# A change to a kernel

A Trainium2 kernel in Tile for eight cores. Each change is traced through the code before it is run; then its result is given, and at the end why.

## The inputs

From the reference program:

~~~python
kernel_name = 'mk_macaron_d1_jaxref_r8_beb9ea'
_drawn_inputs = setup_float32
def setup_float32(seed: int=0):
    np.random.seed(seed)
    _w = jnp.asarray
    def _L0_attn_setup():
        import jax, jax.numpy as jnp
        import numpy as np
        D_MODEL = 128
        N_HEAD = 16
        HEAD_DIM = D_MODEL // N_HEAD
        EPS = 1e-06
        B, T = (4, 128)
        def _eml(x, agg, eps=EPS):
            return jnp.log(jnp.abs(x) + eps) - jnp.log(agg + eps)
        def _split_heads(t):
            b, s, _ = t.shape
            return t.reshape(b, s, N_HEAD, HEAD_DIM).transpose(0, 2, 1, 3)
        key = jax.random.key(0)
        k0, k1, k2, k3 = jax.random.split(key, 4)
        x = jax.random.normal(k0, (B, T, D_MODEL), dtype=jnp.float32)
        bound = 0.1 / np.sqrt(D_MODEL)
        w_qkv = jax.random.uniform(k1, (3 * D_MODEL, D_MODEL), jnp.float32, -bound, bound)
        w_ky = jax.random.uniform(k2, (D_MODEL, D_MODEL), jnp.float32, -bound, bound)
        w_proj = jax.random.uniform(k3, (D_MODEL, D_MODEL), jnp.float32, -bound, bound)
        return {'x': x, 'w_qkv': w_qkv, 'w_ky': w_ky, 'w_proj': w_proj}
    _L0_attn_in = _L0_attn_setup()
    def _L0_ffn_setup():
        import jax, jax.numpy as jnp
        import numpy as np
        S, N, D, F, E = (256, 8, 128, 512, 8)
        STD = 0.02
        key = jax.random.key(0)
        ks = jax.random.split(key, 5)
        x = jax.random.normal(ks[0], (S, N, D), dtype=jnp.float32)
        Wg = jax.random.normal(ks[1], (E, D), dtype=jnp.float32) * STD
        W1 = jax.random.normal(ks[2], (E, F, D), dtype=jnp.float32) * STD
        b1 = jnp.zeros((E, F), dtype=jnp.float32)
        W2 = jax.random.normal(ks[3], (E, D, F), dtype=jnp.float32) * STD
        b2 = jnp.zeros((E, D), dtype=jnp.float32)
        return {'x': x, 'Wg': Wg, 'W1': W1, 'b1': b1, 'W2': W2, 'b2': b2}
    _L0_ffn_in = _L0_ffn_setup()
    _d = {'L0_attn_x': _L0_attn_in['x'], 'L0_attn_w_qkv': _L0_attn_in['w_qkv'], 'L0_attn_w_ky': _L0_attn_in['w_ky'], 'L0_attn_w_proj': _L0_attn_in['w_proj'], 'L0_ffn_Wg': _L0_ffn_in['Wg'], 'L0_ffn_W1': _L0_ffn_in['W1'], 'L0_ffn_b1': _L0_ffn_in['b1'], 'L0_ffn_W2': _L0_ffn_in['W2'], 'L0_ffn_b2': _L0_ffn_in['b2']}
    _x0 = _d['L0_attn_x']
    _d['L0_attn_x'] = jax.random.normal(jax.random.fold_in(jax.random.key(0), 1), (4, 512, 128), dtype=_x0.dtype)
    del _x0
    return _d
def setup_float32(seed=0):
    import zlib
    import numpy as np
    out = dict(_drawn_inputs(seed))
    spreads = {'L0_ffn_b1': (0.0, 0.8), 'L0_ffn_b2': (0.0, 0.457)}
    factors = {'L0_attn_w_qkv': 8.0,
     'L0_attn_w_ky': 8.0,
     'L0_attn_w_proj': 8.0,
     'L0_ffn_Wg': 2.965,
     'L0_ffn_W1': 5.925,
     'L0_ffn_W2': 5.367}
    for name, (base, spread) in spreads.items():
        noise = np.random.default_rng([zlib.crc32(name.encode()), seed]).standard_normal(out[name].shape)
        drawn = base * np.exp(spread * noise) if base else spread * noise
        out[name] = jnp.asarray(drawn.astype(out[name].dtype))
    for name, factor in factors.items():
        out[name] = (out[name] * factor).astype(out[name].dtype)
    return out
def setup_inputs():
    return {k: jnp.asarray(v).astype(jnp.bfloat16) for k, v in setup_float32(0).items()}
~~~

## The kernel

This version passes the check below. Parts that the changes do not touch are left out, as marked.

~~~python
import math
from concourse import mybir, bass
from concourse.libnrt import get_dma_mask_from_physical, logical_to_physical_core_id, PhysicalAddress
AF = mybir.ActivationFunctionType
ALU = mybir.AluOpType
AX = mybir.AxisListType
PSUM = bass.MemoryType.PSUM
BF = mybir.dt.bfloat16
F16 = mybir.dt.float16
F32 = mybir.dt.float32
I32 = mybir.dt.int32
# ... lines 12 to 19 stand in the diff
        "L0_attn_w_ky": ("hbm", None),
        "L0_ffn_W1": (("core_a", "core_b", "hbm"), None, None),
        "L0_ffn_W2": (("core_a", "core_b", "hbm"), None, None),
    }
def phys(arm, r):
    lg = arm.logical - arm.logical % 8 + r
    return logical_to_physical_core_id(lg % 128, arm.node_id_4, trn_type="TRN2")
def peer(arm, r):
    ph = phys(arm, r)
    pa = PhysicalAddress.from_phys(ph)
    return dict(pid=pa.pnc, routing_id=arm.pa.rid, dma_engine_mask=get_dma_mask_from_physical(arm.pa.phys, ph))
def incs(arm, srcs):
    return sum(bin(get_dma_mask_from_physical(phys(arm, s), arm.pa.phys)).count("1") for s in srcs)
ORDER = """
PQ0 Q0 PY0 PK.0 KYa KYb LY.000 K.0 PY1 EX.000 LY.001 KY1 V EX.001 LY.002 VA LY.011 CLIP.000 EX.002 CUM CLIP.001 MASK.000 EX.011
# ... lines 35 to 40 left out
ABS.110 LN.102 PV.100 ABS.111 LN.110 PV.102 NA LN.111 PV.110 PV.111 NB
# ... lines 42 to 45 left out
def kernel(tc, ins, outs):
    nc = tc.nc
    with tc.sbuf_pool(name="cst", bufs=1) as cst, tc.sbuf_pool(name="wk", bufs=2) as wk, \
            tc.sbuf_pool(name="eb", bufs=6) as eb, tc.sbuf_pool(name="gb", bufs=4) as gbp, \
            tc.tile_pool(name="ps", bufs=3, space=PSUM) as pp, tc.tile_pool(name="ps1", bufs=1, space=PSUM) as pp1, \
            tc.manual_schedule(engines={ET.PE, ET.Activation, ET.DVE, ET.Pool, ET.SP}):
        body(tc, nc, ins, outs, cst, wk, eb, gbp, pp, pp1)
def body(tc, nc, ins, outs, cst, wk, eb, gbp, pp, pp1):
    x = ins["L0_attn_x"]
    out = outs[0]
    ve, ac, te, gp = nc.vector, nc.scalar, nc.tensor, nc.gpsimd
    def big():
        return pp.tile([128, 2, 512], F32, name="big")
    def bank(n):
        return pp1.tile([128, 512], F32, name=n)
    W1 = cst.tile([128, 8, 512], BF, name="W1")
    W2 = cst.tile([128, 8, 512], BF, name="W2")
    xall = cst.tile([128, 2, 256], BF, name="xall")
    oall = cst.tile([128, 2, 2, 64], BF, name="oall")
    every = cst.tile([128, 8, 256], BF, name="every")
    w1n = cst.tile([128, 4, 128], BF, name="w1n")
    nc.sync.dma_start(out=w1n[:], in_=ins["L0_ffn_W1"][0].rearrange("(f c) d -> f c d", c=4))
    xb = cst.tile([128, 2, 128], BF, name="xb")
    nc.scalar.dma_start(out=xb[:], in_=x[0].rearrange("(p t) d -> p t d", t=2))
    ac.preload_act_table_set("natural_log_exp_and_others")
    wgn = cst.tile([8, 128], BF, name="wgn")
    nc.sync.dma_start(out=wgn[:], in_=ins["L0_ffn_Wg"][:, :])
# ... lines 73 to 79 stand in the diff
    dif = cst.tile([128, 128], F32, name="dif")
    gp.iota(dif[:], pattern=[[1, 128]], base=0, channel_multiplier=-1, allow_small_or_imprecise_dtypes=True)
    ones = cst.tile([128, 256], BF, name="ones")
    ve.memset(ones[:], 1.0)
# ... lines 84 to 95 stand in the diff
    def bank(n):
        return pp1.tile([128, 512], F32, name=n)
    ve.memset(b1z[:], 0.0)
    for i in range(2):
        nc.sync.dma_start(out=b1z[32 * i:32 * i + 8, :], in_=ins["L0_ffn_b1"][:, :])
    indf = cst.tile([128, 8], F32, name="indf")
    for i in range(4):
        gp.iota(indf[32 * i:32 * i + 32], pattern=[[1, 8]], base=0, channel_multiplier=-1, allow_small_or_imprecise_dtypes=True)
    iota8 = cst.tile([128, 8], F32, name="iota8")
    gp.iota(iota8[:], pattern=[[1, 8]], base=0, channel_multiplier=0, allow_small_or_imprecise_dtypes=True)
    iof = cst.tile([128, 8 * C2], F32, name="iof")
    gp.iota(iof[:], pattern=[[1, 8 * C2]], base=0, channel_multiplier=0, allow_small_or_imprecise_dtypes=True)
# ... lines 108 to 122 stand in the diff
    ve.tensor_scalar(out=identf[:], in0=dif[:], scalar1=0.0, scalar2=None, op0=ALU.is_equal)
    stri = cst.tile([128, 128], BF, name="stri")
    ve.tensor_scalar(out=stri[:], in0=dif[:], scalar1=0.0, scalar2=None, op0=ALU.is_gt)
    ind = cst.tile([128, 8, C2], BF, name="ind")
    ve.tensor_scalar(out=ind[:], in0=indf[:].unsqueeze(2).to_broadcast([128, 8, C2]), scalar1=0.0, scalar2=None, op0=ALU.is_equal)
    base = {}
    for c in (C1, C2):
        base[c] = cst.tile([128, 2, 8], BF, name="base%d" % c)
        ve.tensor_scalar(out=base[c][:], in0=iota8[:].unsqueeze(1).to_broadcast([128, 2, 8]), scalar1=c / 128.0, scalar2=None, op0=ALU.mult)
    io16 = cst.tile([128, 8 * C2], F16, name="io16")
    id16 = cst.tile([128, 128], F16, name="id16")
    utri = cst.tile([128, 128], BF, name="utri")
    cmf = cst.tile([128, 128], F32, name="cmf")
    cmc = cst.tile([128, 128], I32, name="cmc")
    cmi = cst.tile([128, 512], I32, name="cmi")
    cm2 = cst.tile([128, 384], I32, name="cm2")
    def transposes(v, srcs, idn=ident, w=128):
        for i, s in enumerate(srcs):
            te.transpose(out=v[0:s.shape[1], i * w:i * w + s.shape[0]], in_=s, identity=idn[0:s.shape[0], 0:s.shape[0]])
    def warm(o, n, rhs):
        for _ in range(n):
            te.matmul(o, lhsT=ident[:], rhs=rhs, start=True, stop=True, skip_group_check=True)
    def bigbf():
        return big()[:].rearrange("p a b -> p (a b)").bitcast(BF)
    def ln_stats(src):
        mv = wk.tile([128, 2, 2], F32, name="mv")
        st = wk.tile([128, 2, 6], F32, name="st")
        for t in range(2):
            ve.bn_stats(out=st[:, t, :], in_=src[:, t, :])
        for t in range(2):
            ve.bn_aggr(out=mv[:, t, :], in_=st[:, t, :])
        rs = wk.tile([128, 2], F32, name="rs")
        ac.activation(out=rs[:], in_=mv[:, :, 1], func=AF.Ln, bias=epsc[:])
        ac.activation(out=rs[:], in_=rs[:], func=AF.Exp, scale=-0.5)
        return mv, rs
    nc.sync.dma_start(out=wpn[:], in_=ins["L0_attn_w_proj"][:, :])
    def fill(n, h=None):
        o = bank("b")[:, 0:128] if h is None else h[:, 0, 384:512]
        for _ in range(n):
            te.matmul(o, lhsT=ident[:], rhs=ones[:, 0:128], start=h is None, stop=True, skip_group_check=True)
    fill(15)
    v, va1 = bigbf(), bigbf()
    transposes(v, [w1n[:, c, :] for c in range(2)])
    transposes(va1, [w1n[:, c, :] for c in range(2, 4)])
    xT0 = cst.tile([128, 256], F32, name="xT0")
    v2 = bigbf()
    transposes(v2, [xb[:, t, :] for t in range(2)])
# ... lines 170 to 174 left out
    ve.tensor_scalar(out=wgf[:], in0=wgn[:], scalar1=-1.0 / 128, scalar2=0.0, op0=ALU.mult, op1=ALU.add, accum_out=wgm[:])
    ac.activation(out=w1t[:, 0:256], in_=v[:, 0:256], func=AF.Copy)
    ve.tensor_copy(out=w1t[:, 256:512], in_=va1[:, 0:256])
    inc1 = cc.remote_dma_broadcast_einops(W1[:], w1t[:], remote_sem=cc.sems[0], repeat="R p f -> S p R f")
    ve.tensor_scalar(out=wgf[:], in0=wgn[:], scalar1=wgm[:], scalar2=None, op0=ALU.add)
    ac.activation(out=xT0[:], in_=v2[:, 0:256], func=AF.Copy)
    gp.memset(cmi[:], 0x7fffffff)
    gp.memset(cm2[:], 0x7fffffff)
    zer = cst.tile([128, 128], BF, name="zer")
    gp.memset(zer[:], 0.0)
    wpad = cst.tile([128, 3, 8, 32], BF, name="wpad")
    va = cst.tile([128, 4, 8, 9], BF, name="va")
    fill(6)
    wgp = bank("a")
    te.transpose(out=wgp[:, 0:8], in_=wgf[:], identity=identf[0:8, 0:8])
    fill(4)
    st0 = wk.tile([128, 2, 6], F32, name="st")
    ve.bn_stats(out=st0[:, 0, :], in_=xb[:, 0, :])
    ve.tensor_copy(out=wgt[:], in_=wgp[:, 0:8])
    ve.bn_stats(out=st0[:, 1, :], in_=xb[:, 1, :])
    mv0 = wk.tile([128, 2, 2], F32, name="mv")
    for t in range(2):
        ve.bn_aggr(out=mv0[:, t, :], in_=st0[:, t, :])
    ve.tensor_scalar(out=utri[:], in0=dif[:], scalar1=0.0, scalar2=None, op0=ALU.is_ge)
    ve.tensor_scalar(out=id16[:], in0=dif[:], scalar1=0.0, scalar2=None, op0=ALU.is_equal)
    ve.tensor_scalar(out=cmf[:], in0=utri[:], scalar1=-1.0, scalar2=None, op0=ALU.mult)
    ve.tensor_copy(out=io16[:], in_=iof[:])
    wgs = cst.tile([128, 2, 8], BF, name="wgs")
    ve.tensor_copy(out=wgs[:, 0, :], in_=wgt[:])
    ve.tensor_copy(out=cmc[:], in_=cmf[:])
    rs0 = wk.tile([128, 2], F32, name="rs")
    ac.activation(out=rs0[:], in_=mv0[:, :, 1], func=AF.Ln, bias=epsc[:])
    ac.activation(out=rs0[:], in_=rs0[:], func=AF.Exp, scale=-0.5)
    stats1 = (mv0, rs0)
    if True:
        def w2_transposes():
            v = bigbf()
            transposes(v, [w2n[:].rearrange("d (f c) -> d c f", c=4)[:, c, :] for c in range(4)])
            ac.activation(out=w2t[:], in_=v[:, 0:512], func=AF.Copy)
        def w2_broadcast():
            return cc.remote_dma_broadcast_einops(W2[:], w2t[:], remote_sem=cc.sems[1], repeat="R p f -> S p R f")
        def bias1(h, j, C):
            for c in range(4):
                for i in range(2):
                    r = slice(32 * i, 32 * i + 32)
                    te.matmul(h[:, i, c * C:(c + 1) * C], lhsT=b1z[r, :].rearrange("p (f c) -> p c f", c=4)[:, c, :], rhs=ind[r, 2 * j + i, 0:C],
                              start=(c == 0), stop=False, skip_group_check=True)
        def pre_bias(C):
            hs = [big(), big()]
            for j in range(2):
                bias1(hs[j], j, C)
            return hs
        def logits(xTt, C):
            lg, rk = bank("a"), bank("b")
            for t in range(2):
                te.matmul(lg[:, t * 8:t * 8 + 8], lhsT=xTt(t), rhs=wgt[:], start=(t == 0), stop=True, skip_group_check=True)
            te.matmul(rk[:, 0:16], lhsT=ones[:, 0:128], rhs=base[C][:].rearrange("p a b -> p (a b)"), start=True, stop=False, skip_group_check=True)
            return lg, rk
        def moe(src, xTt, dst, first, stats, hs, lr=None, make_src=None):
            C = C1 if first else C2
            NS = 8 * C
            H = NS // 2
            incw2 = None
            if first:
                lr = logits(xTt, C)
# ... lines 240 to 242 left out
            if not first:
                lz = wk.tile([128, 16], F32, name="lz")
                ac.activation(out=lz[:], in_=lg[:, 0:16], func=AF.Copy)
            mx = wk.tile([128, 2, 8], F32, name="mx")
            ix = wk.tile([128, 2, 8], U32, name="ix")
            oh = wk.tile([128, 2, 8], BF, name="oh")
            xn = wk.tile([128, 2, 128], BF, name="xn")
            def norm(t, eng):
                eng.tensor_scalar(out=xn[:, t, :], in0=src[:, t, :], scalar1=mv[:, t, 0:1], scalar2=rs[:, t:t + 1], op0=ALU.subtract, op1=ALU.mult)
            if first:
                mv, rs = stats
                hs = [big()]
                bias1(hs[0], 0, C)
                fill(6, hs[0])
            else:
                fill(7, hs[0])
            for t in range(2):
                ve.max(out=mx[:, t, :], in_=lg[:, t * 8:t * 8 + 8])
            for t in range(2):
                ve.max_index(out=ix[:, t, :], in_max=mx[:, t, :], in_values=lg[:, t * 8:t * 8 + 8])
            ve.tensor_tensor(out=oh[:], in0=iota8[:].unsqueeze(1).to_broadcast([128, 2, 8]), in1=ix[:, :, 0:1].to_broadcast([128, 2, 8]), op=ALU.is_equal)
            z = wk.tile([128, 2, 8], F32, name="zl")
            sl = wk.tile([128, 2], F32, name="sl")
# ... lines 266 to 268 left out
            def zops(eng):
                if not first:
                    for t in range(2):
                        gp.tensor_scalar(out=z[:, t, :], in0=lz[:, t * 8:t * 8 + 8], scalar1=mx[:, t, 0:1], scalar2=rs[:, t:t + 1], op0=ALU.subtract, op1=ALU.mult)
                    zf = z[:].rearrange("p a b -> p (a b)")
                    gp.tensor_tensor(out=zf, in0=etile[:], in1=zf, op=ALU.pow)
                    return
                for t in range(2):
                    eng.tensor_scalar(out=z[:, t, :], in0=lz[:, t * 8:t * 8 + 8], scalar1=mx[:, t, 0:1], scalar2=rs[:, t:t + 1], op0=ALU.subtract, op1=ALU.mult)
                ac.activation(out=z[:], in_=z[:], func=AF.Exp)
                ac.preload_act_table_set("gelu_and_others")
            def slots():
                for t in range(2):
                    ve.scalar_tensor_tensor(out=jk[:, t, :], in0=rk[:, t * 8:t * 8 + 8], scalar=1.0, in1=oh[:, t, :], op0=ALU.mult, op1=ALU.mult, accum_out=sl[:, t:t + 1])
            def place(i):
                for t in range(2):
                    ve.tensor_scalar(out=P[:, t, i * H:(i + 1) * H], in0=io16[:, i * H:(i + 1) * H], scalar1=sl[:, t:t + 1], scalar2=None, op0=ALU.is_equal)
            if first:
                norm(0, gp)
# ... lines 288 to 294 stand in the diff
                pid = nc.sync.partition_id()
# ... lines 296 to 302 stand in the diff
                make_src()
            te.matmul(rk[:, 0:8], lhsT=stri[:], rhs=oh[:, 0, :], start=False, stop=False, skip_group_check=True)
            te.matmul(rk[:, 8:16], lhsT=ones[:, 0:128], rhs=oh[:, 0, :], start=False, stop=False, skip_group_check=True)
            te.matmul(rk[:, 8:16], lhsT=stri[:], rhs=oh[:, 1, :], start=False, stop=False, skip_group_check=True)
            for t in range(2):
                te.matmul(rk[:, 16:24], lhsT=ones[:, 0:128], rhs=oh[:, t, :], start=False, stop=True, skip_group_check=True)
            if first:
                hs.append(big())
                bias1(hs[1], 1, C)
                fill(7, hs[0])
            else:
                fill(11, hs[0])
# ... lines 315 to 330 stand in the diff
                mv = wk.tile([128, 2, 2], F32, name="mv")
                st = wk.tile([128, 2, 6], F32, name="st")
                for t in range(2):
                    ve.bn_stats(out=st[:, t, :], in_=src[:, t, :])
# ... lines 335 to 351 stand in the diff
            X = lambda i: xdp[0] if i == 0 else xdp[1][:, 0, :]
            for i in range(2):
                for t in range(2):
                    te.matmul(X(i)[:, 0:H], lhsT=xn[:, t, :], rhs=P[:, t, i * H:(i + 1) * H], start=(t == 0), stop=(t == 1))
            xd = wk.tile([128, 2, H], BF, name="xd")
            for i in range(2):
                for q in range(2):
                    o, w = xd[:, i, q * 2 * C:(q + 1) * 2 * C], X(i)[:, q * 2 * C:(q + 1) * 2 * C]
                    if i == 0 or not first:
                        ve.tensor_copy(out=o, in_=w)
                    else:
                        ac.activation(out=o, in_=w, func=AF.Copy)
            xdf = xd[:].rearrange("p a b -> p (a b)")
            if first:
                gp.memset(wpad[:].rearrange("p a b c -> p (a b c)"), 0.0)
                gp.memset(va[:].rearrange("p a b c -> p (a b c)"), 1.0)
                cc.wait_inc(cc.sems[0], inc1, acquire=[W1[:]])
                cc.wait_inc(cc.sems[1], incw2, acquire=[W2[:]])
            gs = []
            def mat1(j):
                if j >= 2:
                    hs.append(big())
                    bias1(hs[j], j, C)
                for i in range(2):
                    e = 2 * j + i
                    for c in range(4):
                        te.matmul(hs[j][:, i, c * C:(c + 1) * C], lhsT=W1[:, e, c * 128:(c + 1) * 128], rhs=xdf[:, e * C:(e + 1) * C],
                                  start=False, stop=(c == 3), skip_group_check=True)
                g = gbp.tile([128, 2, 4 * C], BF, name="g")
                if j == 3:
                    for i in range(2):
                        ac.activation(out=g[:, i, :], in_=hs[j][:, i, 0:4 * C], func=AF.Gelu)
# ... lines 384 to 417 stand in the diff
            ve.reciprocal(out=pr[:], in_=pr[:])
            mat1(1)
            mat1(2)
            mat1(3)
            rv = nc.values_load(ci[0:1, 0:1], engines=(ET.PE, ET.Activation, ET.DVE), min_val=0, max_val=256)
            def copy(on_ve, o, i):
                if on_ve:
# ... lines 425 to 455 stand in the diff
                ohf = wk.tile([128, 2, 8], F32, name="ohf")
                ve.tensor_copy(out=ohf[:], in_=oh[:])
                vo = bigbf()
                transposes(vo, [oh[:, t, :] for t in range(2)])
                ohT = wk.tile([8, 256], BF, name="ohT")
                ve.tensor_copy(out=ohT[:], in_=vo[0:8, 0:256])
                vx = bigbf()
                xm = wk.tile([128, 2, 8, 128], BF, name="xm")
                for t in range(2):
                    for e in range(8):
                        ve.tensor_scalar(out=xm[:, t, e, :], in0=xn[:, t, :], scalar1=ohf[:, t, e:e + 1], scalar2=None, op0=ALU.mult)
                transposes(vx, [xm[:, t, e, :] for e in range(8) for t in range(2)])
                xmT = wk.tile([128, 8, 256], BF, name="xmT")
                ve.tensor_copy(out=xmT[:].rearrange("p a b -> p (a b)"), in_=vx[:, 0:2048])
                h = big()
                for c in range(4):
                    o = h[:, c // 2, (c % 2) * 256:(c % 2) * 256 + 256]
                    te.matmul(o, lhsT=b1z[0:8, :].rearrange("p (f c) -> p c f", c=4)[:, c, :], rhs=ohT[:], start=(c % 2 == 0), stop=False, skip_group_check=True)
                    for e in range(8):
                        te.matmul(o, lhsT=W1[:, e, c * 128:(c + 1) * 128], rhs=xmT[:, e, :], start=False, stop=(e == 7), skip_group_check=True)
                g = gbp.tile([128, 4, 256], BF, name="gd", bufs=1)
                ac.activation(out=g[:].rearrange("p a b -> p (a b)"), in_=h[:].rearrange("p a b -> p (a b)"), func=AF.Gelu)
                if first:
                    ac.preload_act_table_set("natural_log_exp_and_others")
                bs = bank("a")
                acc = wk.tile([128, 2, 128], F32, name="acc")
                for t in range(2):
                    te.matmul(bs[:, t * 128:(t + 1) * 128], lhsT=ohT[:, t * 128:(t + 1) * 128], rhs=b2z[:], start=(t == 0), stop=True, skip_group_check=True)
                ve.tensor_copy(out=acc[:].rearrange("p a b -> p (a b)"), in_=bs[:, 0:256])
                for t in range(2):
                    y = big()
                    for c in range(4):
                        for k in range(2):
                            te.matmul(y[:, k, :], lhsT=g[:, c, t * 128:(t + 1) * 128], rhs=W2[:, 4 * k:4 * k + 4, c * 128:(c + 1) * 128],
                                      start=(c == 0), stop=(c == 3))
                    for e in range(8):
                        ve.scalar_tensor_tensor(out=acc[:, t, :], in0=y[:, e // 4, (e % 4) * 128:(e % 4) * 128 + 128], scalar=ohf[:, t, e:e + 1],
                                                in1=acc[:, t, :], op0=ALU.mult, op1=ALU.add)
                    ve.scalar_tensor_tensor(out=dst[:, t, :], in0=acc[:, t, :], scalar=pr[:, t:t + 1], in1=src[:, t, :], op0=ALU.mult, op1=ALU.add)
        x1 = cst.tile([128, 2, 128], F32, name="x1")
        moe(xb, lambda t: xT0[:, t * 128:(t + 1) * 128], x1, True, stats1, None)
        v = bigbf()
        transposes(v, [wqn[:, i, :] for i in range(4)])
        wv = cst.tile([128, 64], BF, name="wv")
        for i, j in ((0, 0), (3, 2), (1, 1)):
            ac.activation(out=wpad[:, j, :, 0:8], in_=v[:, i * 128:i * 128 + 64].rearrange("p (h j) -> p h j", j=8), func=AF.Copy)
        v2 = bigbf()
        transposes(v2, [wpn[:]])
        wpt = cst.tile([128, 128], BF, name="wpt")
        mv = wk.tile([128, 2, 2], F32, name="mv")
        st = wk.tile([128, 2, 6], F32, name="st")
        rs = wk.tile([128, 2], F32, name="rs")
        xn = wk.tile([128, 2, 128], BF, name="xn")
        xnT = cst.tile([128, 256], BF, name="xnT")
        xnTr = xnT[:].rearrange("d (p t) -> d t p", t=2)
        for t in range(2):
            ve.bn_stats(out=st[:, t, :], in_=x1[:, t, :])
            ve.bn_aggr(out=mv[:, t, :], in_=st[:, t, :])
            ac.activation(out=rs[:, t:t + 1], in_=mv[:, t, 1:2], func=AF.Ln, bias=epsc[:])
            ac.activation(out=rs[:, t:t + 1], in_=rs[:, t:t + 1], func=AF.Exp, scale=-0.5)
        for t in range(2):
            ve.tensor_scalar(out=xn[:, t, :], in0=x1[:, t, :], scalar1=mv[:, t, 0:1], scalar2=rs[:, t:t + 1], op0=ALU.subtract, op1=ALU.mult)
        fill(16)
        v0, v1 = bank("a")[:].bitcast(BF), bigbf()
        transposes(v0, [xn[:, 0, :]])
        ac.activation(out=xnTr[:, 0, :], in_=v0[:, 0:128], func=AF.Copy)
        transposes(v1, [xn[:, 1, :]])
        ve.tensor_copy(out=xnTr[:, 1, :], in_=v1[:, 0:128])
        for arm in tc.SwitchCoreId([ET.Pool], n=512):
            r = arm.logical % 8
            for d in (r ^ 1, r):
                cc.remote_dma(xall[:, r & 1, :], xnT[:], remote_sem=cc.sems[2], **peer(arm, d))
            cc.wait_inc(cc.sems[2], incs(arm, (r, r ^ 1)), acquire=[xall[:]])
        ac.activation(out=wv[:], in_=v[:, 256:320], func=AF.Copy)
        ac.activation(out=wpt[:], in_=v2[:, 0:128], func=AF.Copy)
        v = big()
        x1T = cst.tile([128, 256], F32, name="x1T")
        for t in range(2):
            te.transpose(out=v[:, 0, t * 128:(t + 1) * 128], in_=x1[:, t, :], identity=identf[:])
        ac.activation(out=x1T[:], in_=v[:, 0, 0:256], func=AF.Copy)
        ve.tensor_tensor(out=wgs[:, 1, :], in0=wgt[:], in1=wgs[:, 0, :], op=ALU.subtract)
        for o in (cmi[:, 0:128], cm2[:, 0:128], cm2[:, 256:384]):
            ve.tensor_tensor(out=o, in0=o, in1=cmc[:], op=ALU.bitwise_and)
        wpp = bank("b")
        wps = cst.tile([128, 2, 8], BF, name="wps")
        for i in range(2):
            te.matmul(wpp[:, 0:8], lhsT=wpn[:], rhs=wgs[:, i, :], start=(i == 0), stop=(i == 1))
        ve.tensor_copy(out=wps[:, 0, :], in_=wpp[:, 0:8])
        ve.tensor_tensor(out=wps[:, 1, :], in0=wpp[:, 0:8], in1=wps[:, 0, :], op=ALU.subtract)
        xa = xall[:].rearrange("p a b -> p (a b)")
        scale = 1.0 / math.sqrt(8.0)
# ... lines 547 to 549 left out
        def proj(o, j, s):
            te.matmul(o, lhsT=wpad[:, j, 4 * s:4 * s + 4, :].rearrange("p a b -> p (a b)"), rhs=xa, start=True, stop=True)
# ... lines 552 to 561 left out
        R = {}
        def key(c):
            return '%d%d%d' % c
        def scores(c, lhs, rhs):
            s, pr, kk = c
            p = big()
            for kt, col, n in KT[kk]:
                for m in range(2):
                    hh = 2 * pr + m
                    te.matmul(p[:, m, col:col + n], lhsT=lhs[32 * hh:32 * hh + 32, s, kt * 128:(kt + 1) * 128],
                              rhs=rhs[32 * hh:32 * hh + 32, s, kt * 128:512], start=(col == 0), stop=True, skip_group_check=True)
            return p
        def diag(t, kk):
            if kk < 2:
                gp.affine_select(out=t[:, :, 0:128], in_=t[:, :, 0:128], compare_op=ALU.is_ge, fill=0.0, base=0,
                                 pattern=[[0, 2], [1, 128]], channel_multiplier=-1)
            else:
                dv = t[:].rearrange("p m (b c) -> p m b c", b=2)[:, :, :, 0:128]
                gp.affine_select(out=dv, in_=dv, compare_op=ALU.is_ge, fill=0.0, base=0,
                                 pattern=[[0, 2], [0, 2], [1, 128]], channel_multiplier=-1)
# ... lines 582 to 589 left out
        def t_EX(c):
            n = WD[c[2]]
            R['e', c] = e = eb.tile([128, 2, 512], BF, name="e")
            ac.activation(out=e[:, :, 0:n], in_=R['ly', c][:, :, 0:n], func=AF.Exp)
# ... lines 594 to 610 left out
        def spread(eng, s, qt, h, n):
            eng.tensor_copy(out=cbx[:, s, qt, h], in_=c1[:, s, qt, h].unsqueeze(3).to_broadcast([128, 4, n, 32]))
        def t_CA(g):
            s, pr = g
            h = slice(2 * pr, 2 * pr + 2)
            recips(s, h)
            spread(ve, s, slice(0, 4), h, 2)
        def t_CA1():
            recips(1, slice(0, 4))
        def t_CX1():
            spread(gp, 1, slice(0, 4), slice(0, 4), 4)
        def spread_t(s, h, rows):
            R['ct', s] = ct = bank("a")
            for qt in range(4):
                te.matmul(ct[rows, qt * 128:(qt + 1) * 128], lhsT=cbx[:, s, qt, h, :].rearrange("p a b -> p (a b)"),
                          rhs=ident[:], start=(qt == 0), stop=True, skip_group_check=True)
        def t_CT(g):
            s, pr = g
            spread_t(s, slice(2 * pr, 2 * pr + 2), slice(64 * pr, 64 * pr + 64))
        def t_CT1():
            spread_t(1, slice(0, 4), slice(0, 128))
        def t_CB(g):
            s, pr = g
            h = slice(64 * pr, 64 * pr + 64)
            ve.tensor_tensor(out=qc[h, s, :], in0=qT[h, s, :], in1=R['ct', s][h, :], op=ALU.mult)
        def t_CB1():
            ve.tensor_tensor(out=qc[:, 1, :], in0=qT[:, 1, :], in1=R['ct', 1][:, :], op=ALU.mult)
        def t_Z(c):
            R['zp', c] = scores(c, kT, qc)
        def t_ABS(c):
# ... lines 641 to 644 left out
            if key(c) in ABS_ACT:
                ac.activation(out=z[:, :, 0:n], in_=zp[:, :, 0:n], func=AF.Abs)
            else:
                msk = (cmi[:, 0:n] if kk < 2 else cm2[:]).unsqueeze(1).to_broadcast([128, 2, n])
# ... lines 649 to 651 left out
        def t_LN(c):
            n = WD[c[2]]
            R['w', c] = w = gbp.tile([128, 2, 512], BF, name="w")
            ac.activation(out=w[:, :, 0:n], in_=R['z', c][:, :, 0:n], func=AF.Ln, bias=1.0)
        def t_PV(c):
            s, pr, kk = c
            for m, kt, qt, col in blocks(c):
                h = 4 * s + 2 * pr + m
                first = False
                if h < 6:
                    o = R['av'][:, qt * 72 + h * 9:qt * 72 + h * 9 + 9]
                else:
                    if 'av2' not in R:
                        R['av2'] = bank("a")
                        first = True
                    o = R['av2'][:, qt * 18 + m * 9:qt * 18 + m * 9 + 9]
                te.matmul(o, lhsT=R['w', c][:, m, col:col + 128], rhs=va[:, kt, h, :], start=first, stop=(kk == 2), skip_group_check=True)
        def evac(n, o, i):
            if n in EVAC_ACT:
                ac.activation(out=o, in_=i, func=AF.Copy)
            else:
                ve.tensor_copy(out=o, in_=i)
        def t_PQ0():
            R['pq0'] = bank("a")
            proj(R['pq0'][:], 0, 0)
        def t_PY0():
            R['py0'] = bank("b")
            proj(R['py0'][:], 2, 0)
        def t_Q0():
            ac.activation(out=qT[:, 0, :], in_=R['pq0'][:], func=AF.Copy, scale=scale)
# ... lines 682 to 685 left out
        def t_PQ1():
            R['pq1'] = big()
            proj(R['pq1'][:, 0, :], 0, 1)
        def t_PY1():
            R['py1'] = big()
            proj(R['py1'][:, 0, :], 2, 1)
        def t_Q1():
            if 'Q1' in EVAC_ACT:
                ac.activation(out=qT[:, 1, :], in_=R['pq1'][:, 0, :], func=AF.Copy, scale=scale)
            else:
                ve.tensor_scalar(out=qT[:, 1, :], in0=R['pq1'][:, 0, :], scalar1=scale, scalar2=None, op0=ALU.mult)
        def t_KY1():
            evac('KY1', kyT[:, 1, :], R['py1'][:, 0, :])
        def t_PK(s):
            R['pk', s] = big()
# ... lines 701 to 703 left out
        def t_V():
            R['av'] = bank("b")
            te.matmul(R['av'][:, 0:320], lhsT=zer[:], rhs=xa[:, 0:320], start=True, stop=False, skip_group_check=True)
            R['pv'] = p = bank("a")
            for t in range(4):
                te.matmul(p[:, t * 64:(t + 1) * 64], lhsT=xa[:, t * 128:(t + 1) * 128], rhs=wv[:], start=(t == 0), stop=True, skip_group_check=True)
        def t_VA():
            ve.tensor_copy(out=va[:, :, :, 0:8].rearrange("p a b c -> p (a b) c"), in_=R['pv'][:, 0:256].rearrange("p (a c) -> p a c", c=8))
        def t_CUM():
            R['pc'] = pc = bank("a")
            for qt in range(4):
                for kt in range(qt + 1):
                    te.matmul(pc[:, qt * 72:(qt + 1) * 72], lhsT=utri[:] if kt == qt else ones[:, 0:128], rhs=va[:, kt].rearrange("p a b -> p (a b)"),
                              start=(qt == 0 and kt == 0), stop=(kt == qt), skip_group_check=True)
# ... lines 718 to 721 left out
        def t_DL():
            ac.activation(out=dl[:], in_=c0[:].rearrange("p a b c -> p (a b c)"), func=AF.Ln, scale=EPS, bias=1.0)
        def t_ND():
            gp.tensor_tensor(out=nd[:].rearrange("p a b c -> p (a b) c"), in0=cum[:].rearrange("p a b c -> p (a b) c"),
                             in1=dl[:].unsqueeze(2).to_broadcast([128, 32, 9]), op=ALU.mult)
            gp.tensor_scalar(out=nd[:, :, :, 8], in0=nd[:, :, :, 8], scalar1=EPS, scalar2=None, op0=ALU.add)
        osb = cst.tile([128, 4, 8, 8], BF, name="osb")
        rd = cst.tile([128, 4, 8], F32, name="rd")
        def finish(h, n, av):
            ve.tensor_tensor(out=nd[:, :, h, :], in0=nd[:, :, h, :], in1=av, op=ALU.add)
            ve.reciprocal(out=rd[:, :, h], in_=nd[:, :, h, 8])
            ve.tensor_tensor(out=osb[:, :, h, :], in0=nd[:, :, h, 0:8], in1=rd[:, :, h].unsqueeze(3).to_broadcast([128, 4, n, 8]), op=ALU.mult)
        def t_NA():
            finish(slice(0, 6), 6, R['av'][:, 0:288].rearrange("p (a b c) -> p a b c", a=4, b=8)[:, :, 0:6, :])
        def t_NB():
            finish(slice(6, 8), 2, R['av2'][:, 0:72].rearrange("p (a b c) -> p a b c", a=4, b=2))
        fns = {k[2:]: f for k, f in locals().items() if k.startswith('t_')}
        lastpv = [i for i, n in enumerate(ORDER) if n[:2] == 'PV'][-4:]
        fb = None
        for i, n in enumerate(ORDER):
            f, _, a = n.partition('.')
            a = tuple(int(d) for d in a)
            fns[f](*((a[0],) if len(a) == 1 else (a,) if a else ()))
            if i in lastpv:
                fb = fb or big()
                for _ in range(4):
                    te.matmul(fb[:, 0, 0:128], lhsT=ident[:], rhs=ones[:, 0:128], start=True, stop=True, skip_group_check=True)
        for arm in tc.SwitchCoreId([ET.Pool], n=512):
            r = arm.logical % 8
            for d in (r ^ 1, r):
                for i in range(2):
# ... lines 753 to 759 stand in the diff
        transposes(v, [oall[:, t].rearrange("p a b -> p (a b)") for t in range(2)])
        oT = wk.tile([128, 256], BF, name="oT")
        ve.tensor_copy(out=oT[:], in_=v[:, 0:256])
        oTr = oT[:].rearrange("d (p t) -> d t p", t=2)
        for t in range(2):
            for i in range(2):
                te.matmul(lr[0][:, t * 8:t * 8 + 8], lhsT=oTr[:, t, :], rhs=wps[:, i, :], start=False, stop=True, skip_group_check=True)
        p = big()
        for t in range(2):
            te.matmul(p[:, 1, t * 128:(t + 1) * 128], lhsT=oTr[:, t, :], rhs=wpt[:], start=(t == 0), stop=True, skip_group_check=True)
        x2 = cst.tile([128, 2, 128], F32, name="x2")
        def make_x2():
# ... lines 772 to 777 stand in the diff
~~~

## The check

Each version is built for the chip and then run in the instruction-level simulator with its race detector on. The run must end, and the outputs must be finite and agree with the reference within bounds. A version can fail by a data race, a semaphore race, a deadlock, NaN or inf, wrong values, a read of memory that it has not written, or a refusal by the build. The simulator fills memory that was never written with NaN and refuses most reads of bytes that still belong to an earlier tile. Tile gives a tile its slot at its first write; tiles of one tag take their slots in the order in which the code first writes them, while other ready work may be reordered; a deadlock over slots is found when the kernel is built. The race detector takes semaphore waits and drains, with what follows from them, as order. Queue order serves between TensorE's matmuls and transposes, except in the row-tile case below; on another engine it does not order a compute instruction's write after an earlier compute instruction's read, whatever the distance. It also counts as data races, when nothing orders them, two engines on one PSUM bank and 32-partition quadrant, reads included; two matmuls from different row tiles of one tiling mode into one bank and quadrant; and two Pool instructions in which different Q7 cores both read or both write the same 16 partitions, the cores being counted from each operand's start partition. A wait on an engine's compute instruction covers its earlier compute instructions. Most reads of SBUF or PSUM bytes last written under another tensor's name are refused, padding included.

## Change 1, to the kernel above

~~~diff
--- before.py
+++ after.py
@@ -12,8 +12,8 @@
 U32 = mybir.dt.uint32
 ET = mybir.EngineType
 EPS = 1e-6
-CM = 96
 C1, C2 = 64, 80
+CX = C2 - 64
 def input_shard_spec():
     return {
         "L0_attn_x": (("core_a", "core_b"), "hbm", None),
@@ -73,7 +73,6 @@
     w2n = cst.tile([128, 512], BF, name="w2n")
     nc.sync.dma_start(out=w2n[:], in_=ins["L0_ffn_W2"][0])
     b1z = cst.tile([128, 512], BF, name="b1z")
-    ysb = cst.tile([128, 8, 128], BF, name="ysb")
     b2z = cst.tile([8, 128], BF, name="b2z")
     wpn = cst.tile([128, 128], BF, name="wpn")
     wqn = cst.tile([64, 4, 128], BF, name="wqn")
@@ -84,12 +83,12 @@
     ident = cst.tile([128, 128], BF, name="ident")
     ve.tensor_scalar(out=ident[:], in0=dif[:], scalar1=0.0, scalar2=None, op0=ALU.is_equal)
     with tc.collective(replica_groups=[list(range(8))],
-                       shared_outs=[W1[:], W2[:], xall[:], oall[:], every[:]], sems=5) as cc:
+                       shared_outs=[W1[:], W2[:], xall[:], oall[:], every[:]], sems=6) as cc:
         body2(tc, nc, ins, out, cst, wk, eb, gbp, pp, pp1, cc, locals())
 def body2(tc, nc, ins, out, cst, wk, eb, gbp, pp, pp1, cc, L):
     W1, W2, xall, oall, every = (L[k] for k in ("W1", "W2", "xall", "oall", "every"))
-    w1n, xb, wgn, w2n, b1z, b2z, ysb, wpn, wqn, dif, ones, ident = (L[k] for k in (
-        "w1n", "xb", "wgn", "w2n", "b1z", "b2z", "ysb", "wpn", "wqn", "dif", "ones", "ident"))
+    w1n, xb, wgn, w2n, b1z, b2z, wpn, wqn, dif, ones, ident = (L[k] for k in (
+        "w1n", "xb", "wgn", "w2n", "b1z", "b2z", "wpn", "wqn", "dif", "ones", "ident"))
     ve, ac, te, gp = nc.vector, nc.scalar, nc.tensor, nc.gpsimd
     def big():
         return pp.tile([128, 2, 512], F32, name="big")
@@ -108,15 +107,14 @@
     pidx = {}
     pidx[C1] = cst.tile([128, 4], F32, name="pidx64")
     gp.iota(pidx[C1][:], pattern=[[2 * C1, 4]], base=0, channel_multiplier=1, allow_small_or_imprecise_dtypes=True)
-    for c in (C2,):
-        pidx[c] = cst.tile([128, 8], F32, name="pidx%d" % c)
-        gp.memset(pidx[c][:], -1.0)
-        gp.iota(pidx[c][0:c], pattern=[[c, 8]], base=0, channel_multiplier=1, allow_small_or_imprecise_dtypes=True)
-        gp.iota(pidx[c][CM:CM + 1], pattern=[[c, 8]], base=C2, channel_multiplier=0, allow_small_or_imprecise_dtypes=True)
+    pidx[C2] = cst.tile([128, 6], F32, name="pidx80")
+    gp.memset(pidx[C2][:], -1.0)
+    for i in range(2):
+        gp.iota(pidx[C2][64 * i:64 * i + 64, 0:4], pattern=[[2 * C2, 4]], base=C2 * i, channel_multiplier=1, allow_small_or_imprecise_dtypes=True)
+    for i in range(4):
+        gp.iota(pidx[C2][32 * i:32 * i + CX, 4:6], pattern=[[4 * C2, 2]], base=C2 * i + 64, channel_multiplier=1, allow_small_or_imprecise_dtypes=True)
     etile = cst.tile([128, 16], F32, name="etile")
-    mhalf = cst.tile([128, 2], F32, name="mhalf")
     gp.memset(etile[:], math.e)
-    gp.memset(mhalf[:], -0.5)
     epsc = cst.tile([128, 1], F32, name="epsc")
     ve.memset(epsc[:], 1e-5)
     identf = cst.tile([128, 128], F32, name="identf")
@@ -288,7 +286,6 @@
                 incw2 = w2_broadcast()
                 gp.memset(wqn[0:1, 3, 0:2], 0.0)
                 gp.memset(b2z[0:1, 0:2], 0.0)
-                gp.memset(ysb[64:CM].rearrange("p a b -> p (a b)"), 0.0)
                 gp.memset(wqn[0:1, 0:3, 0:2], 0.0)
                 nc.sync.dma_start(out=wqn[:, 3, :], in_=ins["L0_attn_w_ky"][:, :])
                 nc.sync.dma_start(out=b2z[:], in_=ins["L0_ffn_b2"][:, :])
@@ -296,7 +293,6 @@
                 half = pid % 2
                 nc.sync.dma_start(out=wqn[:, 0:3, :],
                                   in_=ins["L0_attn_w_qkv"][:, :].rearrange("(b h r) d -> r b h d", b=3, h=2)[:, :, bass.ds(half, 1), :].squeeze(2))
-                nc.sync.dma_start(out=ysb[CM:CM + 1], in_=ins["L0_ffn_b2"][:, :].unsqueeze(0))
                 zops(ve)
                 norm(1, ve)
             else:
@@ -315,16 +311,23 @@
             slots()
             cm = wk.tile([128, 1], F32, name="cm")
             ve.tensor_reduce(out=cm[:], in_=rk[:, 16:24], axis=AX.X, op=ALU.max)
-            NR = 2 * C if first else CM + 1
-            NB = 2 * C if first else CM
-            slb = wk.tile([128, 2, NR], F16, name="slb%d" % C)
-            if not first:
-                gp.tensor_scalar(out=slb[:, :, CM], in0=ix[:, :, 0], scalar1=float(C), scalar2=float(C2), op0=ALU.mult, op1=ALU.add)
-            gp.tensor_copy(out=slb[:, :, 0:NB], in_=sl[:].unsqueeze(2).to_broadcast([128, 2, NB]))
+            slb = wk.tile([128, 2, 128], F16, name="slb")
+            gp.tensor_copy(out=slb[:], in_=sl[:].unsqueeze(2).to_broadcast([128, 2, 128]))
             s16 = wk.tile([128, 256], F16, name="s16")
-            def slot_rows(bc):
-                for t in range(2):
-                    te.matmul(bc[0:NR, t * 128:(t + 1) * 128], lhsT=slb[:, t, :], rhs=id16[:], start=(t == 0), stop=True, skip_group_check=True)
+            ohT = wk.tile([8, 256], BF, name="ohT1")
+            def slot_rows():
+                bc = bank("a")
+                for t in range(2):
+                    te.matmul(bc[:, t * 128:(t + 1) * 128], lhsT=slb[:, t, :], rhs=id16[:], start=(t == 0), stop=True, skip_group_check=True)
+                vo = bc[:].bitcast(BF)[:, 512:768]
+                transposes(vo, [oh[:, t, :] for t in range(2)])
+                return bc, vo
+            def slot_copies(bc, vo):
+                if first:
+                    ve.tensor_copy(out=s16[:], in_=bc[:, 0:256])
+                else:
+                    ac.activation(out=s16[:], in_=bc[:, 0:256], func=AF.Copy)
+                ac.activation(out=ohT[:], in_=vo[0:8, 0:256], func=AF.Copy)
             if first:
                 place(0)
             else:
@@ -335,17 +338,15 @@
                 for t in range(2):
                     ve.bn_aggr(out=mv[:, t, :], in_=st[:, t, :])
                 rs = wk.tile([128, 2], F32, name="rs")
-                gp.tensor_scalar(out=rs[:], in0=mv[:, :, 1], scalar1=1e-5, scalar2=None, op0=ALU.add)
-                gp.tensor_tensor(out=rs[:], in0=rs[:], in1=mhalf[:], op=ALU.pow)
-                bc = bank("b")
-                slot_rows(bc)
-                fill(9, hs[0])
-                ac.activation(out=s16[0:CM + 1, :], in_=bc[0:CM + 1, 0:256], func=AF.Copy)
+                ac.activation(out=rs[:], in_=mv[:, :, 1], func=AF.Ln, bias=epsc[:])
+                ac.activation(out=rs[:], in_=rs[:], func=AF.Exp, scale=-0.5)
+                ac.preload_act_table_set("gelu_and_others")
+                sr = slot_rows()
+                fill(7, hs[0])
+                slot_copies(*sr)
                 place(0)
-                nb = wk.tile([128, 1], F32, name="nb")
-                ve.scalar_tensor_tensor(out=nb[:], in0=mv[:, 1, 0:1], scalar=-1.0, in1=rs[:, 1:2], op0=ALU.mult, op1=ALU.mult)
-                ac.activation(out=xn[:, 1, :], in_=src[:, 1, :], func=AF.Identity, bias=nb[:], scale=rs[:, 1:2])
                 norm(0, ve)
+                norm(1, ve)
                 zops(gp)
             place(1)
             xdp = [bank("b"), big()]
@@ -384,34 +385,31 @@
                 else:
                     ac.activation(out=g[:], in_=hs[j][:, :, 0:4 * C], func=AF.Gelu)
                 gs.append(g)
-            def mat2(j, i, o, own=False):
-                for c in range(4):
-                    te.matmul(o, lhsT=gs[j][:, i, c * C:(c + 1) * C], rhs=W2[:, 2 * j + i, c * 128:(c + 1) * 128], start=(c == 0 and (own or i == 0)), stop=(c == 3),
-                              skip_group_check=True)
             def mat2_pair(j, o):
                 for c in range(4):
                     for i in range(2):
-                        te.matmul(o[C * i:C * i + C, 0:128], lhsT=gs[j][:, i, c * C:(c + 1) * C], rhs=W2[:, 2 * j + i, c * 128:(c + 1) * 128],
+                        te.matmul(o[64 * i:64 * i + 64, 0:128], lhsT=gs[j][:, i, c * C:c * C + 64], rhs=W2[:, 2 * j + i, c * 128:(c + 1) * 128],
                                   start=(c == 0), stop=(c == 3), skip_group_check=True)
+            def mat2_quad(q, o):
+                te.matmul(o[:, 0:128], lhsT=zer[:], rhs=ident[:], start=True, stop=False, skip_group_check=True)
+                for c in range(4):
+                    for i in range(4):
+                        j, k = 2 * q + i // 2, i % 2
+                        te.matmul(o[32 * i:32 * i + CX, 0:128], lhsT=gs[j][:, k, c * C + 64:(c + 1) * C], rhs=W2[:, 4 * q + i, c * 128:(c + 1) * 128],
+                                  start=False, stop=(c == 3), skip_group_check=True)
             def comb(cb, e, y):
                 for t in range(2):
-                    te.matmul(cb[:, t * 128:(t + 1) * 128], lhsT=PT[0:NR, e, t * 128:(t + 1) * 128], rhs=y[0:NR, e, :],
-                              start=(e == 0 and t == 0), stop=(e == NG - 1 and not first), skip_group_check=True)
+                    te.matmul(cb[:, t * 128:(t + 1) * 128], lhsT=PT[:, e, t * 128:(t + 1) * 128], rhs=y[:, e, :],
+                              start=(e == 0 and t == 0), stop=False, skip_group_check=True)
             mat1(0)
             if first:
-                bc = bank("a")
-                slot_rows(bc)
-                ve.tensor_copy(out=s16[:], in_=bc[:, 0:256])
-                vo = bank("b")[:].bitcast(BF)
-                transposes(vo, [oh[:, t, :] for t in range(2)])
-                ohT = wk.tile([8, 256], BF, name="ohT1")
-                ac.activation(out=ohT[:], in_=vo[0:8, 0:256], func=AF.Copy)
+                slot_copies(*slot_rows())
             ci = wk.tile([128, 1], I32, name="ci")
             ve.tensor_copy(out=ci[:], in_=cm[:])
-            NG = 4 if first else 8
+            NG = 4 if first else 6
             PT = wk.tile([128, NG, 256], BF, name="PT%d" % NG)
             for e in range(NG):
-                ve.tensor_scalar(out=PT[0:NR, e, :], in0=s16[0:NR, :], scalar1=pidx[C][0:NR, e:e + 1], scalar2=None, op0=ALU.is_equal)
+                ve.tensor_scalar(out=PT[:, e, :], in0=s16[:], scalar1=pidx[C][:, e:e + 1], scalar2=None, op0=ALU.is_equal)
             pr = wk.tile([128, 2], F32, name="pr")
             ve.tensor_reduce(out=se[:], in_=z[:], axis=AX.X, op=ALU.add)
             ve.tensor_scalar(out=pr[:], in0=se[:], scalar1=2.0, scalar2=None, op0=ALU.mult)
@@ -425,31 +423,19 @@
                     ve.tensor_copy(out=o, in_=i)
                 else:
                     ac.activation(out=o, in_=i, func=AF.Copy)
+            yb = cst.tile([128, NG, 128], BF, name="yb%d" % NG)
+            for k, w, v in ([(0, "a", 1), (1, "b", 1), (2, "big", 1), (3, "big", 0)] if first else
+                            [(0, "a", 1), (1, "b", 1), (4, "big", 1), (2, "big", 1), (3, "a", 0), (5, "big", 1)]):
+                o = big()[:, 0, :] if w == "big" else bank(w)
+                mat2_pair(k, o) if k < 4 else mat2_quad(k - 4, o)
+                copy(v, yb[:, k, :], o[:, 0:128])
             if first:
-                y64 = cst.tile([128, 4, 128], BF, name="y64")
-                for j in range(4):
-                    o = bank("ab"[j]) if j < 2 else big()[:, 0, :]
-                    mat2_pair(j, o)
-                    copy(j % 2 == 1, y64[:, j, :], o[:, 0:128])
                 ac.preload_act_table_set("natural_log_exp_and_others")
-                yc = bank("b")
-                for e in range(4):
-                    comb(yc, e, y64)
-                for t in range(2):
-                    te.matmul(yc[:, t * 128:(t + 1) * 128], lhsT=ohT[:, t * 128:(t + 1) * 128], rhs=b2z[:], start=False, stop=True, skip_group_check=True)
-            else:
-                ys = [bank("a"), bank("b"), big()[:, 0, :]]
-                for j in range(3):
-                    for i in range(2):
-                        mat2(j, i, ys[j][0:C, i * 128:(i + 1) * 128])
-                    copy(j % 2 == 1, ysb[0:C, 2 * j:2 * j + 2, :].rearrange("p a b -> p (a b)"), ys[j][0:C, 0:256])
-                y3 = [big()[:, 0, :], bank("a")]
-                for i in range(2):
-                    mat2(3, i, y3[i][0:C, 0:128], True)
-                    copy(i == 0, ysb[0:C, 6 + i, :], y3[i][0:C, 0:128])
-                yc = bank("b")
-                for e in range(8):
-                    comb(yc, e, ysb)
+            yc = bank("b")
+            for k in range(NG):
+                comb(yc, k, yb)
+            for t in range(2):
+                te.matmul(yc[:, t * 128:(t + 1) * 128], lhsT=ohT[:, t * 128:(t + 1) * 128], rhs=b2z[:], start=False, stop=True, skip_group_check=True)
             for t in range(2):
                 ve.scalar_tensor_tensor(out=dst[:, t, :], in0=yc[:, t * 128:(t + 1) * 128], scalar=pr[:, t:t + 1], in1=src[:, t, :], op0=ALU.mult, op1=ALU.add)
             with tc.If(rv > C, preferred_fallthrough_block=False):
@@ -753,7 +739,6 @@
                     cc.remote_dma(oall[:, i, r & 1, :], osb[:, 2 * (d & 1) + i].rearrange("p a b -> p (a b)"),
                                   remote_sem=cc.sems[3], **peer(arm, d))
             cc.wait_inc(cc.sems[3], 2 * incs(arm, (r, r ^ 1)), acquire=[oall[:]])
-        ac.preload_act_table_set("gelu_and_others")
         hs = pre_bias(C2)
         lr = logits(lambda t: x1T[:, t * 128:(t + 1) * 128], C2)
         v = bigbf()
@@ -772,6 +757,11 @@
             ve.tensor_tensor(out=x2[:], in0=x1[:], in1=p[:, 1, 0:256].rearrange("p (t d) -> p t d", t=2), op=ALU.add)
         x3 = cst.tile([128, 2, 128], BF, name="x3")
         moe(x2, None, x3, False, None, hs, lr, make_x2)
-        inc5 = cc.remote_dma_broadcast_einops(every[:], x3[:].rearrange("p a b -> p (a b)"), remote_sem=cc.sems[4], repeat="R p f -> S p R f")
-        cc.wait_inc(cc.sems[4], inc5, acquire=[every[:]])
-    nc.sync.dma_start(out=out[:, :, :].rearrange("b s d -> (b s) d").rearrange("(r p t) d -> p r (t d)", r=8, t=2), in_=every[:])
+        HP = 64
+        for i in range(2):
+            r = slice(HP * i, HP * i + HP)
+            inc5 = cc.remote_dma_broadcast_einops(every[r], x3[r].rearrange("p a b -> p (a b)"), remote_sem=cc.sems[4 + i], repeat="R p f -> S p R f")
+        for i in range(2):
+            r = slice(HP * i, HP * i + HP)
+            cc.wait_inc(cc.sems[4 + i], inc5, acquire=[every[r]])
+            (nc.sync, nc.scalar)[i].dma_start(out=out[:, :, :].rearrange("b s d -> (b s) d").rearrange("(r p t) d -> p r (t d)", r=8, t=2)[r], in_=every[r])
~~~

### Trace

1. Hunks in order.
   - Constants: `CM` goes, `CX = 16` comes.
   - `ysb` goes, and its place in `L`. `sems=5` becomes 6.
   - `pidx[C2]` becomes [128, 6], with a memset and six iotas on Pool. `mhalf` goes.
   - The `ysb` memset and its b2 DMA go.
   - `slb` is [128, 2, 128] in both calls. `slot_rows` takes bank "a" and also holds the `oh` transposes. `slot_copies` is new.
   - Second call: `rs` from Ln/Exp on ACT, a gelu preload, `norm(1, ve)`; `nb` and the Identity activation go.
   - `mat2` goes, `mat2_pair` is fixed at 64 rows, `mat2_quad` is new, `comb` uses 128 rows. NG is 4 or 6, `yb4`/`yb6` replace `y64`/`ysb`, and b2 is added through `ohT` in both calls.
   - One preload goes before `pre_bias(C2)`.
   - The final broadcast and store are split into two 64-partition halves on `sems[4]` and `sems[5]`.

2. Do removed names survive? In the printed code `CM`, `ysb`, `mhalf`, `y64`, `mat2`, `NR`, `NB` and `nb` lose all their uses. Some lines are left out and are not guessed at. The new local `v` in `moe` is a loop variable, and the helper `w2_transposes` has its own `v`.

3. The `pidx80` values. Columns 0..3: row p of half i holds 160k + 80i + p with p in 0..63, which is expert 2k+i, ranks 0..63. Column 3, half 1 starts at 560 = 80·7. Columns 4..5: rows 32i..32i+15 hold 320q + 80i + 64 + p, which is expert 4q+i, ranks 64..79; the last is 320+240+64+15 = 639. Other rows stay -1.0 and match no slot. Each of the 640 slots appears once.

4. The Pool writes there. `gp.memset(pidx[C2][:], -1.0)` has core 4 on partitions 64..79, and the iota at 64 has core 0 there. The bytes overlap, so Tile has a write-after-write dependency on which to place a wait. A harder pair: iota `[0:64, 0:4]` has core 2 on 32..47, and iota `[32:48, 4:6]` has core 0 there, in other columns. Are they ordered? The Trainium skill's GPSIMD reference says that consecutive Pool instructions are no barrier between cores. Both touch one tile whose memset precedes them, but a wait on the memset does not order the two iotas. The printed `indf` iotas give the same shape: core 0 at start 32, then `iota8` from start 0 with core 2 on 32..47 and no shared bytes. That pair stood in a version that passed, so either the builder orders such pairs or disjoint bytes are not reported. It stays a residual doubt. The start partitions 0/32/64/96 with 64, 64 and 16 rows are regular.

5. `slot_rows`: bank "a", fp32 columns 0:256 are bytes 0..1023; `bitcast(BF)[:, 512:768]` is bytes 1024..1535. No overlap. The bf16 transposes clear the bank's written bits, but both `bc` matmuls are finished and nothing accumulates there later. Output rows are 0:8, and `vo[0:8, 0:256]` is what is read.

6. In the first call DVE reads `bc` and ACT reads `vo`, two engines on one bank. A collision? Both are parts of the same tile `bank("a")`, and Tile serializes same-bank accesses of two engines within a tensor. In the second call both copies are on ACT. Closed.

7. Bank "a" in the second call held `lg`. Its readers are the `lz` copy, `ve.max` and `ve.max_index`, all issued before `slot_rows`; `zops(gp)` reads `lz` in SBUF. The slot frees without waiting on anything later. `rk` stays in "b" until `slots` and the `cm` reduce, then `xdp[0]` takes "b".

8. The second call's statistics. `mv` comes from DVE, then Ln with `epsc` = 1e-5 and Exp with scale -0.5 give (var+eps)^-0.5, as before. `xn` is now written by DVE for both t, before the X matmuls. ACT's queue is `lz`, Ln, Exp, preload, `s16`, `ohT`; DVE reaches `place(0)` without needing `s16`. No cycle.

9. `mat2_quad(0)`: `zer` (memset by Pool much earlier) with start=True writes 0 over 128 rows and 128 columns and sets bits. Then c=0, i=0 writes rows 0..15 from `gs[0][:, 0, 64:80]`; i=3 writes rows 96..111 from `gs[1][:, 1, 64:80]` with W2 expert 3; the last, c=3, reads 304:320. All add. Row tiles: K is 128 throughout, so only column tiles differ, and the PE queue serves. Rows 16..31 of each quadrant remain 0, so the full copy into `yb` reads written data.

10. `mat2_pair`: i=0 clears quadrants 0..1, i=1 clears 2..3, so neither start clears the other's sums. Lhs is c·80..c·80+64 in the second call.

11. Slots of "big" (three). Second call: hs0, hs1, then v and p in turn, xdp1, hs2 after xdp1 is copied, hs3 after gelu 0, quad 0 after gelu 1, pair 2 after gelu 2, quad 1 after gelu 3 or a copy. All `mat1` stand before all `mat2` in PE order and gelus precede the copies on ACT. Bank "a" serves `bc`, pair 0, pair 3; "b" serves `xdp[0]`, pair 1, `yc`. The four `g` tiles fit the pool's 4 buffers. No deadlock.

12. `comb`: `PT[:, e]` is written on 128 rows since `s16`, `pidx` and `slb` all have 128. Start at e=0, t=0 clears the bank, t=1 overwrites, and the `ohT`×`b2z` matmuls close. The bias replaces the old row 96 of `ysb`. `ohT` is rebound in the `If` only after these uses. Slot values up to 639 are exact in fp16.

13. Space: `ysb` (2 KiB) leaves, `yb6` (1.5 KiB) comes, `PT` shrinks from eight to six rows; no growth of note.

14. The final halves. `every[r]` is [64, 8, 256] and `x3[r]` flattens to [64, 256]. Each half has its own semaphore, so one half's increments cannot fill the other's wait. `inc5` kept from i=1 is used for both; shapes and peers are equal, so the counts should agree. Each store reads only `every[r]` after the wait that acquires it, and the store slice `[r]` is on p, 128 long. The ACT queue is legal for a DMA.

15. Removed preload: Ln/Exp come before the gelu preload, and every Gelu after it. The table order is sound.

16. Weighing. No certain fault was met. The riskiest access is the DVE/ACT pair on bank "a", closed by both views coming from one `bc = bank("a")`; next is the Pool pair of step 4. The forecast is a pass.

Verdict before the run: it passes the check (chance of passing: 80 in 100).

### Result

The version passed the check.

## Why change 1 passed

A near version deadlocked:

~~~text
concourse.bass_interp.DeadlockException: Deadlock detected!
Tile big_5372 (needed by I-5375, InstMatmult from kernel.py::355) is waiting for a slot of tag 'big' (without tag= or offset=, a tile's tag is its name) of pool 'ps' (bufs=3); all of that tag's slots are held by big_5254, big_5255, big_5352.
If the tiles on a line above must be live at the same time, raise bufs= for their tag or give some of them another tag.
Core 0, ins I-5376, InstMatmult from kernel.py::355 deadlocked waiting for instruction I-5375, InstMatmult from kernel.py::355 to start in instruction I-5376
[cut]
~~~

From that version to this one:

~~~diff
--- before.py
+++ after.py
@@ -320,5 +320,5 @@
                 for t in range(2):
                     te.matmul(bc[:, t * 128:(t + 1) * 128], lhsT=slb[:, t, :], rhs=id16[:], start=(t == 0), stop=True, skip_group_check=True)
-                vo = bank("b")[:].bitcast(BF) if first else bigbf()
+                vo = bc[:].bitcast(BF)[:, 512:768]
                 transposes(vo, [oh[:, t, :] for t in range(2)])
                 return bc, vo
@@ -344,4 +344,5 @@
                 sr = slot_rows()
                 fill(7, hs[0])
+                slot_copies(*sr)
                 place(0)
                 norm(0, ve)
@@ -403,6 +404,5 @@
             mat1(0)
             if first:
-                sr = slot_rows()
-            slot_copies(*sr)
+                slot_copies(*slot_rows())
             ci = wk.tile([128, 1], I32, name="ci")
             ve.tensor_copy(out=ci[:], in_=cm[:])
~~~

The place most exposed is the second call's use of the "big" tag, with `bufs=3`. `pre_bias` leaves `hs[0]` and `hs[1]` live until their gelus, so one slot is left for `xdp = [bank("b"), big()]`.

In the near version `vo` was `bigbf()` in the second call and took that slot. Its reader, the `ohT` copy in `slot_copies`, was coded after `mat1(0)`. On ACT it therefore stood behind gelu 0. Gelu 0 waits for `mat1(0)` on PE, which stands behind the X matmuls, and those need `xdp[1]`. That closes the cycle.

The message fits: big_5372 is wanted by I-5375, an InstMatmult, while big_5254, big_5255 and big_5352 hold the slots. Counted from `sr = slot_rows()` at line 344, line 355 of the near version is the `te.matmul(X(i)[:, 0:H], ...` line, and of its two outputs only `xdp[1]` has this tag. In code order the "big" tiles before it are `hs[0]`, `hs[1]`, `v`, `p` and `vo`. Because `xdp[1]` is the tile now waiting, `vo` already has its slot, so the three holders are `hs[0]`, `hs[1]` and `vo`.

Two lines now prevent it. `vo = bc[:].bitcast(BF)[:, 512:768]` keeps the transposes in bank "a", outside the tag. `slot_copies(*sr)` before `place(0)` puts both ACT copies ahead of gelu 0, so bank "a" frees too. Either line alone was not run.

The rule is the message's: a tile waits until one of its tag's three slots is released.

The trace in hindsight. The forecast was right. Step 11 decided it, with steps 5 and 8: `vo` sits in bank "a", ACT runs `s16` and `ohT` before any gelu, and `xdp[1]` is the third "big" tile. 

The pass settles for the checker the Pool doubt of step 4 (iotas on 32..47 by core 2 and core 0, different columns), the DVE and ACT reads of one bank in step 6, and the shared `inc5` of step 14. It does not settle how these behave on a chip. Step 4 leaned partly on the earlier version having passed, and step 2 left the omitted lines open.

To carry over. When a temporary PSUM tile is moved between tags or its evacuation is moved later, count that tag's live tiles at the next allocation, and check that the evacuating instruction does not stand, on its own engine, behind work that needs that allocation.
